# A change to a kernel

A Trainium2 kernel in Tile. Each change is traced through the code before it is run; then its result is given, and at the end why.

## The inputs

The reference program's inputs, by name, type and shape:

~~~text
x: float32 [8, 256, 256]
ctx_1024: float32 [8, 77, 256]
fside_Bx16xSxS2_0: float32 [8, 16, 256, 77]
fside_SxS2_0: float32 [256, 77]
mask_BxS2_bf0: bool [8, 77]
mask_BxS2_bk0: bool [8, 77]
L0_attn_W_in: float32 [1024, 256]
L0_attn_W_conv: float32 [512, 1, 4]
L0_attn_b_conv: float32 [512]
L0_attn_W_out: float32 [256, 512]
L0_attn_fA_log: float32 [512, 16]
L0_attn_fD: float32 [512]
L0_attn_fWx: float32 [96, 512]
L0_attn_fWdt: float32 [512, 64]
L0_attn_fbdt: float32 [512]
L0_attn_bA_log: float32 [512, 16]
L0_attn_bD: float32 [512]
L0_attn_bWx: float32 [96, 512]
L0_attn_bWdt: float32 [512, 64]
L0_attn_bbdt: float32 [512]
L0_xattn_ln_m_g: float32 [256]
L0_xattn_ln_m_b: float32 [256]
L0_xattn_ln_l_g: float32 [256]
L0_xattn_ln_l_b: float32 [256]
L0_xattn_Wq: float32 [256, 1024]
L0_xattn_Wkv: float32 [256, 2048]
L0_xattn_Wout: float32 [1024, 256]
L0_ffn_router_w: float32 [256, 8]
L0_ffn_router_b: float32 [8]
L0_ffn_sw1: float32 [256, 512]
L0_ffn_sb1: float32 [512]
L0_ffn_sw2: float32 [512, 256]
L0_ffn_sb2: float32 [256]
L0_ffn_rw1: float32 [8, 256, 512]
L0_ffn_rb1: float32 [8, 512]
L0_ffn_rw2: float32 [8, 512, 256]
L0_ffn_rb2: float32 [8, 256]
L1_attn_w_qkv: float32 [256, 768]
L1_attn_w_pre: float32 [16, 16]
L1_attn_w_post: float32 [16, 16]
L1_attn_w_out: float32 [256, 256]
L1_attn_b_out: float32 [256]
L1_xattn_Wq: float32 [256, 256]
L1_xattn_bq: float32 [256]
L1_xattn_Wk: float32 [256, 256]
L1_xattn_bk: float32 [256]
L1_xattn_Wv: float32 [256, 256]
L1_xattn_bv: float32 [256]
L1_xattn_Wo: float32 [256, 256]
L1_xattn_bo: float32 [256]
L1_ffn_Wq: float32 [4, 256, 256]
L1_ffn_bq: float32 [4, 256]
L1_ffn_Wk: float32 [4, 256, 256]
L1_ffn_bk: float32 [4, 256]
L1_ffn_Wv: float32 [4, 256, 256]
L1_ffn_bv: float32 [4, 256]
L1_ffn_Wg1: float32 [256, 128]
L1_ffn_bg1: float32 [128]
L1_ffn_Wg2: float32 [128, 4]
L1_ffn_bg2: float32 [4]
L1_ffn_Wo: float32 [256, 256]
L1_ffn_bo: float32 [256]
L2_attn_Wq: float32 [256, 256]
L2_attn_Wk: float32 [256, 256]
L2_attn_Wv: float32 [256, 256]
L2_attn_Wo: float32 [256, 256]
L2_xattn_ln_x_g: float32 [256]
L2_xattn_ln_x_b: float32 [256]
L2_xattn_ln_l_g: float32 [256]
L2_xattn_ln_l_b: float32 [256]
L2_xattn_q_gamma: float32 [64]
L2_xattn_k_gamma: float32 [64]
L2_xattn_W_q: float32 [256, 256]
L2_xattn_W_kv: float32 [256, 512]
L2_xattn_W_out: float32 [256, 256]
L2_xattn_b_out: float32 [256]
L2_ffn_k0: bool [512, 1024]
L2_ffn_k1: bool [1024, 1024]
L2_ffn_k2: bool [1024, 256]
L2_ffn_s0: float32 []
L2_ffn_s1: float32 []
L2_ffn_s2: float32 []
L3_attn_g1: float32 [256]
L3_attn_g2: float32 [256]
L3_attn_W_lin: float32 [256, 256]
L3_attn_b_lin: float32 [256]
L3_attn_W_conv: float32 [256, 256]
L3_attn_b_conv: float32 [256]
L3_attn_W_lin2: float32 [256, 256]
L3_attn_b_lin2: float32 [256]
L3_attn_Wa: float32 [256, 256]
L3_attn_ba: float32 [256]
L3_attn_Wx: float32 [256, 256]
L3_attn_bx: float32 [256]
L3_attn_Lam: float32 [256]
L3_attn_W1: float32 [256, 256]
L3_attn_b1: float32 [256]
L3_attn_W2: float32 [256, 256]
L3_attn_b2: float32 [256]
L3_attn_W3: float32 [256, 256]
L3_attn_b3: float32 [256]
L3_xattn_wq: float32 [256, 16, 64]
L3_xattn_wk: float32 [256, 16, 64]
L3_xattn_wv: float32 [256, 16, 64]
L3_xattn_wo: float32 [16, 64, 256]
L3_xattn_bo: float32 [256]
L3_ffn_w_up: float32 [1024, 256]
L3_ffn_w_down: float32 [256, 1024]
~~~

## The kernel

This version passes the check below. Parts that the changes do not touch are left out, as marked.

~~~python
from contextlib import ExitStack
import numpy as np
import concourse.bass as bass
import concourse.tile as tile
from concourse import mybir
F32 = mybir.dt.float32
U8 = mybir.dt.uint8
I32 = mybir.dt.int32
AF = mybir.ActivationFunctionType
ALU = mybir.AluOpType
AX = mybir.AxisListType
PSUM = bass.MemoryType.PSUM
DRAM = bass.MemoryType.DRAM
B, S, D = 8, 256, 256
C = 77
NB = 4
H = 16
BIG = 1e30
AHEAD = 4000
class Pack:
    def __init__(self):
        self.parts, self.at, self.n = [], {}, 0
    def add(self, name, a):
        a = np.asarray(a)
        shape = a.shape[1:]
        a = a.reshape(a.shape[0], -1)
        if a.shape[0] < 128:
            a = np.concatenate([a, np.zeros((128 - a.shape[0], a.shape[1]), a.dtype)], 0)
        self.at[name] = (self.n, shape)
        self.parts.append(a)
        self.n += a.shape[1]
    def mat(self, name, w):
        k, m = w.shape
        self.add(name, w.reshape(k // 128, 128, m).transpose(1, 0, 2))
    def col(self, name, v):
        self.add(name, v.reshape(-1, 128).T)
    def array(self):
        return np.ascontiguousarray(np.concatenate(self.parts, 1))
class View:
    def __init__(self, t, at):
        self.t, self.at = t, at
    def __getitem__(self, name):
        off, shape = self.at[name]
        n = int(np.prod(shape))
        v = self.t[:, off : off + n]
        if len(shape) == 2:
            v = v.rearrange("p (a b) -> p a b", a=shape[0])
        elif len(shape) == 3:
            v = v.rearrange("p (a b c) -> p a b c", a=shape[0], b=shape[1])
        return v
def constants():
# ... lines 52 to 71 left out
    k.add("row", p[:, None].astype(f))
    k.add("slots", np.broadcast_to(np.arange(32, dtype=f)[None, :], (128, 32)))
    k.add("slotrows", np.broadcast_to(np.arange(8, dtype=f)[None, :] * f(128), (128, 8)))
    for n in (8, 4):
# ... lines 76 to 78 left out
def apart(v, fill=0.0):
    w = np.zeros((*v.shape[:-1], H, 32), np.float32)
    w[..., :16] = v.reshape(*v.shape[:-1], H, 16)
    w[..., 16] = fill
    return w.reshape(*v.shape[:-1], H * 32)
def alibi():
    i, j = np.arange(128)[:, None], np.arange(128)[None, :]
    dist = np.concatenate([j - i, j + np.where(i < 64, 64, 128) - (i + 128)], 1)
    mask = np.where((dist <= 0) & (dist >= -64), 0, -BIG).astype(np.float32)
    slope = (2.0 ** (-(np.arange(H) + 1) * (8.0 / H))).astype(np.float32)
    return (dist.astype(np.float32)[:, None, :] * slope[None, :, None] + mask[:, None, :]).astype(np.float32)
def swap_halves(w):
    k, m = w.shape
    return w.reshape(k, m // 16, 2, 8)[:, :, ::-1, :].reshape(k, m)
def layout(a):
    arrays, at = {}, {}
    def put(name, pack):
        arrays[name], at[name] = pack.array(), pack.at
    def rows(name, *pairs):
        place, n = {}, 0
        for key, v in pairs:
            place[key] = (n, np.asarray(v).shape)
            n += np.asarray(v).size
        arrays[name] = np.concatenate([np.asarray(v).reshape(1, -1) for _, v in pairs], 1)
        at[name] = place
# ... lines 104 to 182 left out
    p.add("gq", np.tile(a[n + "q_gamma"], 2).reshape(128, 1))
    p.add("gk", np.tile(a[n + "k_gamma"], 2).reshape(128, 1))
# ... lines 185 to 211 left out
def pairs_of(t):
    return t.rearrange("p (b t) -> p b t", b=2)
class Base:
    def __init__(self, ctx, tc, d, at):
        self.tc, self.nc, self.d, self.at = tc, tc.nc, d, at
        nc = tc.nc
        const = ctx.enter_context(tc.tile_pool(name="const", bufs=1, side="left"))
        self.dram = ctx.enter_context(tc.tile_pool(name="dram", bufs=1, space=DRAM))
        n = d["consts"].shape[1]
        ct = const.tile([128, n], F32, name="consts")
        nc.sync.dma_start(ct, d["consts"])
        self.k = View(ct, at["consts"])
        self.neghalf = const.tile([128, 8], F32, name="neghalf")
# ... lines 225 to 227 left out
        for blk in range(NB):
            t = const.tile([128, 4, D], F32, name=f"x{blk}")
            nc.sync.dma_start(t, xd[:, 4 * blk : 4 * blk + 4, :])
            self.x.append(t)
class Net:
    def __init__(self, base, blks, side):
        self.base, self.blks, self.side = base, blks, side
        self.tc, self.nc, self.d, self.at = base.tc, base.nc, base.d, base.at
        self.k, self.neghalf = base.k, base.neghalf
        self.ident = self.k["ident"]
        self.turn = 0
    def scope(self, **psum):
        es = ExitStack()
        def pool(name, n, **kw):
            return es.enter_context(
                self.tc.tile_pool(name=f"{name}_{self.side}", bufs=n, side=self.side, reuse_waits="tile", **kw)
            )
        self.work = pool("work", 1)
        self.small = pool("small", 2)
        self.ps = {k: pool(k, n, space=PSUM) for k, n in psum.items()}
        return es
    def weights(self, i, split=1):
        src = self.d[f"w{i}"]
        n = src.shape[1]
        m = self.d[f"r{i}"].shape[1] if f"r{i}" in self.d and src.dtype != U8 else 0
        t = self.work.tile([128, n + m], src.dtype, name=f"w{i}")
        step = -(-n // split)
        for j in range(0, n, step):
            e = min(n, j + step)
            self.nc.sync.dma_start(t[:, j:e], src[:, j:e])
        w = View(t[:, :n], self.at[f"w{i}"])
        if not m:
            return w
        return w, self.row_biases(i, t[:, n : n + m])
    def row_biases(self, i, t):
        src = self.d[f"r{i}"]
        self.nc.sync.dma_start(t, src.to_broadcast([128, src.shape[1]]))
        return View(t, self.at[f"r{i}"])
    def context(self, kind, blk):
        t = self.work.tile([128, 2, 2 * C], F32, name="ctx_" + kind)
        self.nc.sync.dma_start(t, self.base.ctx[kind][:, :, 2 * blk * C : 2 * (blk + 1) * C])
        return t
    def bank(self, pool="mm"):
        return self.ps[pool].tile([128, 512], F32, name=pool, tag=pool)
    def copy(self, out, in_):
        self.turn = (self.turn + 1) % 3
        if self.turn:
            self.nc.scalar.copy(out, in_)
        else:
            self.nc.vector.tensor_copy(out, in_)
    def mms(self, out, pairs):
        pairs = list(pairs)
        for n, (lhs, rhs) in enumerate(pairs):
            self.nc.tensor.matmul(out, lhsT=lhs, rhs=rhs, start=n == 0, stop=n == len(pairs) - 1)
    def together(self, products):
        with self.tc.manual_schedule(engines={mybir.EngineType.PE}):
            for n, (out, lhs, rhs, start, stop, at) in enumerate(products):
                with self.tc.high_priority(offset=AHEAD) if n else ExitStack():
                    self.nc.tensor.matmul(out, lhsT=lhs, rhs=rhs, start=start, stop=stop, tile_position=at)
    def norm(self, srcs, out, rows=128):
        nc, n = self.nc, len(srcs)
        mv = self.small.tile([128, n, 2], F32, name="mv", tag=f"mv{n}")
        for i, s in enumerate(srcs):
            st = self.small.tile([128, 6], F32, name="st", tag="st")
            nc.vector.bn_stats(st[:rows], s)
            nc.vector.bn_aggr(mv[:rows, i, :], st[:rows])
        ve = self.small.tile([128, n], F32, name="ve", tag=f"ve{n}")
        nc.vector.tensor_scalar(ve[:rows], mv[:rows, :, 1], 1e-5, None, ALU.add)
        rs = self.small.tile([128, n], F32, name="rs", tag=f"rs{n}")
# ... lines 297 to 311 left out
                nc.vector.tensor_scalar(o, p, gain[:, kc : kc + 1], None, ALU.mult)
            else:
                nc.vector.tensor_scalar(o, p, gain[:, kc : kc + 1], bias[:, kc : kc + 1], ALU.mult, ALU.add)
    def x(self, blk, i):
        return self.base.x[blk][:, i, :]
    def normed(self, blk):
        xn = self.work.tile([128, 4, D], F32, name="xn")
        self.norm([self.x(blk, i) for i in range(4)], xn)
        return xn
    def normed_turned(self, blk, bufs=2):
        xn = self.normed(blk)
        xt = self.work.tile([128, 2, 512], F32, name="xt", bufs=bufs)
        self.turned(xn, [xt[:, kc, :] for kc in range(2)])
        return xt
    def add_rows(self, blk, bias):
        xs = self.base.x[blk]
        self.nc.gpsimd.tensor_tensor(xs, xs, bias.unsqueeze(1).to_broadcast([128, 4, D]), ALU.add)
    def add_product(self, blk, i, pairs):
        ps = self.bank()[:, :D]
        self.mms(ps, pairs)
        xs = self.x(blk, i)
        self.nc.vector.tensor_tensor(xs, ps, xs, ALU.add)
    def project(self, blk, b, ao, w):
        for i in range(2):
            self.add_product(
                blk, 2 * b + i, [(ao[:, c, i * 128 : i * 128 + 128], w[:, c, :]) for c in range(ao.shape[1])]
            )
    def reciprocal(self, v, n):
        r = self.small.tile([128, n], F32, name="rc", tag=f"rc{n}")
        self.nc.vector.reciprocal(r, v)
        return r
    def ranks(self, p, n, m, rank):
        nc = self.nc
        for i in range(n):
            mine = p[:, i, :].unsqueeze(2).to_broadcast([128, m, m])
            other = p[:, i, :].unsqueeze(1).to_broadcast([128, m, m])
            gt = self.small.tile([128, m, m], F32, name="gt", tag=f"gt{m}")
            eq = self.small.tile([128, m, m], F32, name="eq", tag=f"eq{m}")
            nc.vector.tensor_tensor(gt, other, mine, ALU.is_gt)
            nc.vector.tensor_tensor(eq, other, mine, ALU.is_equal)
            nc.vector.tensor_tensor(eq, eq, self.k[f"before{m}"].rearrange("p (a b) -> p a b", a=m), ALU.mult)
            nc.vector.tensor_tensor(gt, gt, eq, ALU.add)
            nc.vector.tensor_reduce(rank[:, i, :], gt, AX.X, ALU.add)
    def top2(self, p, n, m, of):
        rank = self.small.tile([128, n, m], F32, name="rank", tag=f"rank{m}")
        self.ranks(p, n, m, rank)
        w = self.small.tile([128, n, m], F32, name="top", tag=f"top{m}")
        self.nc.vector.scalar_tensor_tensor(w, rank, 1.5, of, ALU.is_lt, ALU.mult)
        return w
    def softmax_small(self, lg, n, m):
        nc = self.nc
        mx = self.small.tile([128, n], F32, name="smx", tag=f"smx{n}")
        nc.vector.tensor_reduce(mx, lg, AX.X, ALU.max)
        nc.vector.tensor_tensor(lg, lg, mx.unsqueeze(2).to_broadcast([128, n, m]), ALU.subtract)
        nc.scalar.activation(lg, lg, AF.Exp)
        sm = self.small.tile([128, n], F32, name="ssm", tag=f"ssm{n}")
        nc.vector.tensor_reduce(sm, lg, AX.X, ALU.add)
        r = self.reciprocal(sm, n)
        nc.vector.tensor_tensor(lg, lg, r.unsqueeze(2).to_broadcast([128, n, m]), ALU.mult)
def context(base):
    net = Net(base, range(NB), "left")
    nc = net.nc
    base.ctx = {kind: base.dram.tile([128, 2, B * C], F32, name="ctx_" + kind) for kind in ("raw", "nrm")}
    with net.scope(mm=4):
        rows = net.work.tile([C, B, D], F32, name="rows")
        nc.sync.dma_start(rows, net.d["ctx"].rearrange("b s c -> s b c"))
        z = net.work.tile([C, B, D], F32, name="z")
        net.norm([rows[:, b, :] for b in range(B)], z, rows=C)
        for src, kind in ((rows, "raw"), (z, "nrm")):
            dst = net.work.tile([128, 2, B * C], F32, name="turned_" + kind)
            for kc in range(2):
                for g in range(2):
                    ps = net.bank()
                    for j in range(4):
                        nc.tensor.transpose(
                            ps[:, j * C : j * C + C],
                            src[:, 4 * g + j, kc * 128 : kc * 128 + 128],
                            net.ident[:C, :C],
                        )
                    net.copy(dst[:, kc, g * 4 * C : (g + 1) * 4 * C], ps[:, : 4 * C])
            nc.sync.dma_start(base.ctx[kind], dst)
def ssm(net):
    nc = net.nc
    deep = 2 if net.side == "left" else 1
    with net.scope(mm=2, y=1):
        work = net.work
        w = net.weights(0, 3)
        neg_a, skip = {}, work.tile([128, 4], F32, name="skip")
        for d in "fb":
            e = work.tile([128, 4, 16], F32, name=f"nega_{d}")
            nc.scalar.activation(e, w[d + "A"], AF.Exp)
            nc.vector.tensor_scalar(e, e, -1.0, None, ALU.mult)
            neg_a[d] = e
        nc.vector.tensor_tensor(skip, w["fD"], w["bD"], ALU.add)
        for blk in net.blks:
            xt = net.normed_turned(blk, bufs=deep)
            u = work.tile([128, 4, 2, S], F32, name="u", bufs=deep)
            for c in range(4):
                ps = net.bank()
                net.mms(ps, [(w["W_in"][:, k, c * 128 : c * 128 + 128], xt[:, k, :]) for k in range(2)])
                u0 = work.tile([128, 2, 3 + S], F32, name="u0", bufs=2)
                nc.gpsimd.memset(u0[:, :, 0:3], 0.0)
                nc.scalar.copy(u0[:, :, 3:], pairs_of(ps))
                acc = work.tile([128, 2, S], F32, name="acc", bufs=2)
                nc.vector.tensor_scalar(
                    acc, u0[:, :, 0:S], w["conv"][:, c, 0:1], w["b_conv"][:, c : c + 1], ALU.mult, ALU.add
                )
                for k in range(1, 4):
                    nc.vector.scalar_tensor_tensor(
                        acc, u0[:, :, k : k + S], w["conv"][:, c, k : k + 1], acc, ALU.mult, ALU.add
                    )
                nc.scalar.activation(u[:, c], acc, AF.Silu)
                yield
            dbc, rows = {}, {}
            for d in "fb":
                ps = net.bank()
                net.mms(pairs_of(ps[:96]), [(w[d + "Wx"][:, c, :], u[:, c]) for c in range(4)])
                dbc[d] = work.tile([96, 512], F32, name="dbc_" + d, bufs=deep)
                nc.scalar.copy(dbc[d], ps[:96])
                rows[d] = net.base.dram.tile([32, 512], F32, name=f"rows{blk}{d}")
                nc.sync.dma_start(rows[d], dbc[d][64:96])
            yield
            for b in range(2):
                tok = slice(b * S, (b + 1) * S)
                y = [net.ps["y"].tile([128, 512], F32, name=f"y{c}") for c in range(2)]
                for d in "fb":
                    dl = work.tile([128, 4, S], F32, name="dl", bufs=2)
                    du = work.tile([128, 4, S], F32, name="du", bufs=2)
                    for c in range(0, 4, 2):
                        ps = net.bank()
                        for n in range(2):
                            cols = slice((c + n) * 128, (c + n) * 128 + 128)
                            net.mms(ps[:, n * S : (n + 1) * S], [(w[d + "Wdt"][:64, cols], dbc[d][:64, tok])])
                        nc.vector.tensor_tensor(
                            dl[:, c : c + 2, :],
                            pairs_of(ps),
                            w[d + "bdt"][:, c : c + 2].unsqueeze(2).to_broadcast([128, 2, S]),
                            ALU.add,
                        )
                    nc.vector.scalar_tensor_tensor(du, dl, -1.0, dl, ALU.mult, ALU.min)
                    nc.scalar.activation(du, du, AF.Exp)
                    nc.scalar.activation(du, du, AF.Ln, bias=1.0)
                    nc.vector.scalar_tensor_tensor(dl, dl, 0.0, du, ALU.max, ALU.add)
                    nc.gpsimd.tensor_tensor(du, dl, u[:, :, b], ALU.mult)
                    first = 0 if d == "f" else S - 1
                    nc.vector.memset(dl[:, :, first : first + 1], BIG)
                    order = slice(None) if d == "f" else slice(None, None, -1)
                    by_state = rows[d].rearrange("(k n) t -> n k t", k=2)
                    yield
                    for n in range(16):
                        if n % 2 == 0:
                            bc = work.tile([128, 2, 2, S], F32, name="rep", bufs=1 + deep)
                            for m in range(2):
                                nc.sync.dma_start(
                                    bc[:, m], by_state[n + m : n + m + 1, :, tok].to_broadcast([128, 2, S])
                                )
                        for c in range(2):
                            st = net.bank()
                            for m in range(2):
                                nc.scalar.activation(
                                    st[:, m * S : (m + 1) * S],
                                    dl[:, 2 * c + m, :],
                                    AF.Exp,
                                    scale=neg_a[d][:, 2 * c + m, n : n + 1],
                                )
                            both = [128, 2, S]
                            db = work.tile([128, 512], F32, name="db", bufs=3)
                            nc.gpsimd.tensor_tensor(
                                pairs_of(db),
                                du[:, 2 * c : 2 * c + 2, :],
                                bc[:, n % 2, 0, :].unsqueeze(1).to_broadcast(both),
                                ALU.mult,
                            )
                            nc.vector.tensor_tensor_scan(
                                st[:, order], st[:, order], db[:, order], 0.0, ALU.mult, ALU.add
                            )
                            hc = work.tile([128, 512], F32, name="hc", bufs=3)
                            nc.vector.tensor_tensor(
                                pairs_of(hc),
                                pairs_of(st),
                                bc[:, n % 2, 1, :].unsqueeze(1).to_broadcast(both),
                                ALU.mult,
                            )
                            nc.tensor.matmul(
                                y[c],
                                lhsT=net.ident,
                                rhs=hc,
                                start=d == "f" and n == 0,
                                stop=d == "b" and n == 15,
                            )
                            yield
                g = work.tile([128, 4, S], F32, name="g")
                for c in range(4):
                    nc.vector.scalar_tensor_tensor(
                        g[:, c, :],
                        u[:, c, b],
                        skip[:, c : c + 1],
                        y[c // 2][:, c % 2 * S : (c % 2 + 1) * S],
                        ALU.mult,
                        ALU.add,
                    )
                for c in range(0, 4, 2):
                    ps = net.bank()
                    for n in range(2):
                        cols = slice(512 + (c + n) * 128, 640 + (c + n) * 128)
                        net.mms(ps[:, n * S : (n + 1) * S], [(w["W_in"][:, k, cols], xt[:, k, tok]) for k in range(2)])
                    res = work.tile([128, 2, S], F32, name="res", bufs=deep)
                    nc.scalar.activation(res, pairs_of(ps), AF.Silu)
                    nc.vector.scalar_tensor_tensor(
                        g[:, c : c + 2, :], res, 0.5, g[:, c : c + 2, :], ALU.mult, ALU.mult
                    )
                net.project(blk, b, g, w["W_out"])
                yield
def joined(net, blk, w, names):
    nc = net.nc
    gm, bm, gl, bl = (w[k] for k in names)
    ctx = net.context("nrm", blk)
    xn = net.normed(blk)
    net.norm([xn[:, i, :] for i in range(4)], xn)
    kv = net.work.tile([128, 2, 2, C + S], F32, name="kv")
    net.turned(xn, [kv[:, kc, :, C:] for kc in range(2)], gl, bl)
    for kc in range(2):
        nc.vector.tensor_scalar(
            kv[:, kc, :, :C],
            ctx[:, kc, :].rearrange("p (b t) -> p b t", b=2),
            gm[:, kc : kc + 1],
            bm[:, kc : kc + 1],
            ALU.mult,
            ALU.add,
        )
    return kv
NK = C + S
CH = NK // 3
def perceive(net, c, q, k, v, mask, av):
    nc = net.nc
    pv = net.work.tile([CH, 2, 3, S], F32, name="pv", bufs=2)
    for i in range(2):
        sc = net.ps["sc"].tile([128, 2, 512], F32, name="sc")
        net.together(
            (
                sc[:, e, :NK],
                q[64 * e : 64 * e + 64, i * 128 : i * 128 + 128],
                k[64 * e : 64 * e + 64, :],
                True,
                True,
                (64 * e, 0),
            )
            for e in (1, 0)
        )
        if mask is not None:
            nc.vector.tensor_tensor(
                sc[:, :, :C], sc[:, :, :C], mask.unsqueeze(1).to_broadcast([128, 2, C]), ALU.add
            )
        nm = net.small.tile([128, 2], F32, name="pnm", tag="pnm", bufs=3)
        nc.vector.tensor_reduce(nm, sc[:, :, :NK], AX.X, ALU.max, negate=True)
        sm = net.small.tile([128, 2], F32, name="psm", tag="psm", bufs=3)
        ex = net.work.tile([128, 2, NK], F32, name="pex", bufs=2)
        for e in range(2):
            nc.scalar.activation(
                ex[:, e, :], sc[:, e, :NK], AF.Exp, bias=nm[:, e : e + 1], accum_out=sm[:, e : e + 1]
            )
        r = net.small.tile([128, 2], F32, name="prc", tag="prc", bufs=3)
        nc.vector.reciprocal(r, sm)
        for e in range(2):
            nc.vector.tensor_scalar(ex[:, e, :], ex[:, e, :], r[:, e : e + 1], None, ALU.mult)
        for e in range(2):
            pt = net.bank()
            for j in range(3):
                nc.tensor.transpose(pt[:CH, j * 128 : j * 128 + 128], ex[:, e, j * CH : (j + 1) * CH], net.ident)
            net.copy(pv[:, e, :, i * 128 : i * 128 + 128], pt[:CH, :384].rearrange("p (j t) -> p j t", j=3))
    net.together(
        (av[64 * e : 64 * e + 64, :], v[:, j, e * 64 : e * 64 + 64], pv[:, e, j, :], j == 0, j == 2, (0, 64 * e))
        for j in range(3)
        for e in (1, 0)
    )
def perceiver16(net):
    nc = net.nc
    with net.scope(mm=1, sc=1, av=1):
        w = net.weights(1, 4)
        for blk in net.blks:
            kv = joined(net, blk, w, ("ln_m_g", "ln_m_b", "ln_l_g", "ln_l_b"))
            yield
            for b in range(2):
                v = net.work.tile([CH, 3, 1024], F32, name="v")
                for n in range(2):
                    for j in range(3):
                        ps = net.bank()
                        net.mms(
                            ps[:CH],
                            [
                                (
                                    kv[:, kc, b, j * CH : (j + 1) * CH],
                                    w["Wkv"][:, kc, 1024 + n * 512 : 1536 + n * 512],
                                )
                                for kc in range(2)
                            ],
                        )
                        net.copy(v[:, j, n * 512 : n * 512 + 512], ps[:CH])
                        yield
                ao = net.work.tile([128, 8, S], F32, name="ao")
                for c in range(8):
                    cs = slice(c * 128, c * 128 + 128)
                    q = net.work.tile([128, S], F32, name="q", bufs=3)
                    k = net.work.tile([128, NK], F32, name="k", bufs=3)
                    ps = net.bank()[:, :S]
                    net.mms(ps, [(w["Wq"][:, kc, cs], kv[:, kc, b, C:]) for kc in range(2)])
                    nc.scalar.mul(q, ps, 0.125)
                    ps = net.bank()[:, :NK]
                    net.mms(ps, [(w["Wkv"][:, kc, cs], kv[:, kc, b, :]) for kc in range(2)])
                    net.copy(k, ps)
                    yield
                    if c % 2 == 0:
                        av = net.bank("av")
                    perceive(net, c, q, k, v[:, :, cs], None, pairs_of(av)[:, c % 2])
                    if c % 2 == 1:
                        net.copy(ao[:, c - 1 : c + 1, :], pairs_of(av))
                    yield
                net.project(blk, b, ao, w["Wo"])
                yield
def moe(net):
    nc = net.nc
    nt = 4 * len(net.blks)
    ns = 2 * nt + 7
    with net.scope(mm=2, o=2):
        es = net.work
        w, r = net.weights(2)
        table, results = net.base.slots[net.side]
        zero = es.tile([128, D], F32, name="zero")
        nc.gpsimd.memset(zero, 0.0)
        nc.sync.dma_start(
            table.rearrange("(s p) c -> p s c", p=128), zero.unsqueeze(1).to_broadcast([128, ns, D])
        )
        ones = es.tile([128, 128], F32, name="ones")
        nc.gpsimd.memset(ones, 1.0)
        probs = es.tile([128, nt, 8], F32, name="probs")
        rank = es.tile([128, nt, 8], F32, name="rank")
        top = es.tile([128, nt, 8], F32, name="top")
        xns, xts = [], []
        for n, blk in enumerate(net.blks):
            xn = es.tile([128, 4, D], F32, name="xn", bufs=len(net.blks))
            net.norm([net.x(blk, i) for i in range(4)], xn)
            xt = es.tile([128, 2, 512], F32, name="xt", bufs=len(net.blks))
            net.turned(xn, [xt[:, kc, :] for kc in range(2)])
            xns.append(xn)
            xts.append(xt)
            ps = net.bank()
            for i in range(4):
                net.mms(
                    ps[:, i * 8 : i * 8 + 8],
                    [(xt[:, kc, i * 128 : i * 128 + 128], w["router"][:, kc, :]) for kc in range(2)],
                )
            p = probs[:, 4 * n : 4 * n + 4, :]
            nc.vector.tensor_tensor(
                p,
                ps[:, :32].rearrange("p (i e) -> p i e", i=4),
                r["router_b"].unsqueeze(1).to_broadcast([128, 4, 8]),
                ALU.add,
            )
            net.softmax_small(p, 4, 8)
            net.ranks(p, 4, 8, rank[:, 4 * n : 4 * n + 4, :])
            net.add_rows(blk, r["sb2"])
            yield
        nc.vector.scalar_tensor_tensor(top, rank, 1.5, probs, ALU.is_lt, ALU.mult)
        rows, gate, which = places(net, nt, ns, ones, rank, probs)
        spread = []
        for t in range(nt):
            for k in range(2):
                spread.append(
                    nc.gpsimd.indirect_dma_start(
                        table,
                        bass.IndirectOffsetOnAxis(ap=rows[:, k, t : t + 1], axis=0),
                        xns[t // 4][:, t % 4, :],
                        None,
                    )
                )
        apart_from_each_other(net, spread)
        yield
        def shared(n):
            blk, xt = net.blks[n], xts[n]
            h = es.tile([128, 4, 512], F32, name="h")
            for c in range(4):
                ps = net.bank()
                net.mms(ps, [(w["sw1"][:, kc, c * 128 : c * 128 + 128], xt[:, kc, :]) for kc in range(2)])
                nc.scalar.activation(h[:, c, :], ps, AF.Gelu, bias=w["sb1"][:, c : c + 1])
                yield
            for i in range(4):
                pairs = [(h[:, c, i * 128 : i * 128 + 128], w["sw2"][:, c, :]) for c in range(4)]
                o = net.bank("o")
                nc.tensor.transpose(o[:8, 256:384], top[:, 4 * n + i, :], net.ident)
                tw = es.tile([8, 128], F32, name="tw", bufs=2)
                nc.vector.tensor_copy(tw, o[:8, 256:384])
                pairs.append((tw, w["rb2"][:8, :]))
                net.mms(o[:, :D], pairs)
                xs = net.x(blk, i)
                nc.vector.tensor_tensor(xs, o[:, :D], xs, ALU.add)
                yield
        for n in range(len(net.blks)):
            yield from shared(n)
        for s in range(ns):
            we = es.tile([128, 2052], F32, name="we", bufs=3)
            nc.gpsimd.indirect_dma_start(
                we, None, net.d["experts"], bass.IndirectOffsetOnAxis(ap=which[:, s : s + 1], axis=0)
            )
            w1 = we[:, :1024].rearrange("p (k m) -> p k m", k=2)
            w2 = we[:, 1024:2048].rearrange("p (k m) -> p k m", k=4)
            xs = es.tile([128, D], F32, name="xs", bufs=3)
            read_after(net, nc.sync.dma_start(xs, table[s * 128 : s * 128 + 128, :]), spread)
            ps = net.bank()
            for kc in range(2):
                nc.tensor.transpose(ps[:, kc * 128 : kc * 128 + 128], xs[:, kc * 128 : kc * 128 + 128], net.ident)
            xt = es.tile([128, 2, 128], F32, name="xst", bufs=2)
            nc.vector.tensor_copy(xt, ps[:, :256].rearrange("p (k t) -> p k t", k=2))
            ps = net.bank()
            h = es.tile([128, 4, 128], F32, name="hs", bufs=2)
            for c in range(4):
                cols = slice(c * 128, c * 128 + 128)
                net.mms(ps[:, cols], [(w1[:, kc, cols], xt[:, kc, :]) for kc in range(2)])
            for c in range(4):
                nc.scalar.activation(
                    h[:, c, :], ps[:, c * 128 : c * 128 + 128], AF.Gelu, bias=we[:, 2048 + c : 2049 + c]
                )
            yield
            o = net.bank("o")[:, :D]
            net.mms(o, [(h[:, c, :], w2[:, c, :]) for c in range(4)])
            ys = es.tile([128, D], F32, name="ys", bufs=2)
            net.copy(ys, o)
            nc.sync.dma_start(results[s * 128 : s * 128 + 128, :], ys)
            yield
        for t in range(nt):
            xs = net.x(net.blks[t // 4], t % 4)
            for k in range(2):
                got = es.tile([128, D], F32, name="got", bufs=4)
                nc.gpsimd.indirect_dma_start(
                    got, None, results, bass.IndirectOffsetOnAxis(ap=rows[:, k, t : t + 1], axis=0)
                )
                nc.vector.scalar_tensor_tensor(xs, got, gate[:, k, t : t + 1], xs, ALU.mult, ALU.add)
            yield
def places(net, nt, ns, ones, rank, probs):
    nc, es, k = net.nc, net.work, net.k
    sel = es.tile([128, 2, nt, 8], F32, name="sel")
    for n in range(2):
        nc.vector.tensor_scalar(sel[:, n], rank, float(n), None, ALU.is_equal)
    cum = es.tile([128, nt + 1, 8], F32, name="cum")
    nc.vector.memset(cum[:, 0, :], 0.0)
    for t in range(nt):
        nc.vector.scalar_tensor_tensor(cum[:, t + 1, :], rank[:, t, :], 1.5, cum[:, t, :], ALU.is_lt, ALU.add)
    mine = es.tile([128, nt, 8], F32, name="mine")
    nc.vector.tensor_scalar(mine, rank, 1.5, None, ALU.is_lt)
    ps = net.bank()
    flat = lambda v: v.rearrange("p t e -> p (t e)")
    net.mms(ps[:, : nt * 8], [(k["ahead"], flat(mine)), (ones, flat(cum[:, :nt, :]))])
    net.mms(ps[:, nt * 8 : nt * 8 + 8], [(ones, cum[:, nt, :])])
    cube = [128, 8, 8]
    t = es.tile(cube, F32, name="cube")
    count = es.tile([128, 3, 8], F32, name="count")
# ... lines 767 to 781 left out
    pos = es.tile([128, nt, 8], F32, name="pos")
# ... lines 783 to 790 left out
    gate = es.tile([128, 2, nt], F32, name="gate")
    at = es.tile([128, 2, nt], F32, name="at")
    rows = es.tile([128, 2, nt], I32, name="rows")
    each = es.tile([128, 2, nt, 8], F32, name="each")
# ... lines 795 to 798 left out
    nc.vector.tensor_tensor(count[:, 2, :], count[:, 2, :], count[:, 1, :], ALU.add)
    wide = [128, ns, 8]
    past = es.tile(wide, F32, name="past")
    nc.vector.tensor_tensor(
        past,
        k["slots"][:, :ns].unsqueeze(2).to_broadcast(wide),
        count[:, 2, :].unsqueeze(1).to_broadcast(wide),
        ALU.is_ge,
    )
    expert = es.tile([128, ns], F32, name="expert")
# ... lines 809 to 811 left out
    which = es.tile([128, ns], I32, name="which")
    nc.vector.tensor_copy(which, expert)
    return rows, gate, which
def apart_from_each_other(net, writes):
    key = f"spread_{net.side}"
    for ins in writes:
        net.tc.add_to_no_dep_group(key, ins.ins)
        net.tc.declare_no_dep(ins.ins, group=key, reason="rows of their own")
def read_after(net, read, writes):
    for ins in writes:
        net.tc.add_manual_dep(
            read.ins,
            ins.ins.name,
            mybir.DependencyInfo(mybir.DependencyClass.Sync, mybir.DependencyReason.DATA),
            reason="written by it",
        )
def roped(net, xt, w, rot, c0, out):
    nc = net.nc
    both = [128, 2, S]
    for c in range(2):
        cols = slice(c0 + c * 128, c0 + c * 128 + 128)
        t = out[:, c, :]
        s = net.work.tile([128, 512], F32, name="rope_s", bufs=2)
# ... lines 835 to 841 left out
def talking(net):
    nc = net.nc
    with net.scope(mm=1, sc=1, pt=1, o=1):
        work = net.work
        w, r = net.weights(3, 2)
        for blk in net.blks:
# ... lines 848 to 850 left out
            q = work.tile([128, 2, 512], F32, name="q", bufs=2)
            k = work.tile([128, 2, 512], F32, name="k", bufs=2)
# ... lines 853 to 856 left out
            v = work.tile([128, 4, D], F32, name="v", bufs=2)
# ... lines 858 to 862 left out
            for b in range(2):
                tok = slice(b * S, (b + 1) * S)
                o = net.bank("o")
                for h in range(H):
                    qs = work.tile([128, 2, S], F32, name="qs", bufs=2)
# ... lines 868 to 877 left out
                    nm = net.small.tile([128, 2], F32, name="nm", tag="nm", bufs=3)
                    nc.vector.tensor_reduce(nm, pairs_of(sc), AX.X, ALU.max, negate=True)
                    ex = work.tile([128, 2, S], F32, name="ex", bufs=2)
                    sm = net.small.tile([128, 2], F32, name="sm", tag="sm", bufs=3)
# ... lines 882 to 889 left out
                    rc = net.small.tile([128, 2], F32, name="rc", tag="rc", bufs=3)
# ... lines 891 to 893 left out
                    vh = work.tile([128, 2, D], F32, name="vh", bufs=2)
# ... lines 895 to 907 left out
                    pv = work.tile([128, 2, S], F32, name="pv", bufs=2)
# ... lines 909 to 920 left out
                ao = work.tile([128, 2, S], F32, name="ao", bufs=2)
# ... lines 922 to 924 left out
def by_parity(net, out, ps, bias, scale):
    for e in range(2):
        net.nc.vector.tensor_scalar(out[e], ps, bias, scale[:, e : e + 1], ALU.add, ALU.mult)
def flags(net, name):
    nc = net.nc
    raw = net.work.tile([128, B * C], U8, name=name + "_raw")
    nc.sync.dma_start(raw, net.d[name].to_broadcast([128, B * C]))
    m = net.work.tile([128, B, C], F32, name=name)
    nc.vector.tensor_copy(m.rearrange("p b c -> p (b c)"), raw)
    return m
def one_parity(t, e):
    return t.rearrange("p (h e d) -> p h e d", e=2, d=16)[:, :, e, :]
def zeroed(net, shape, name, n=2):
    ts = [net.work.tile(shape, F32, name=f"{name}{i}") for i in range(n)]
    for t in ts:
        net.nc.gpsimd.memset(t, 0.0)
    return ts
def biased(net):
    nc = net.nc
    with net.scope(mm=1, sc=2, av=1):
        work = net.work
# ... lines 946 to 949 left out
        for blk in net.blks:
            ctx = net.context("raw", blk)
            kt = work.tile([128, 2, 2 * C], F32, name="kt", bufs=2)
# ... lines 953 to 959 left out
            q = work.tile([128, 2, 2, 512], F32, name="q")
# ... lines 961 to 965 left out
            for b in range(2):
# ... lines 967 to 974 left out
                bias = work.tile([128, 2, C], F32, name="bias", bufs=2)
# ... lines 976 to 978 left out
                pv = [work.tile([C, 8, S], F32, name="pv", bufs=2) for c in range(2)]
                for i in range(2):
                    s = work.tile([128, 16, C], F32, name="s", bufs=2)
# ... lines 982 to 1026 left out
                ao = work.tile([128, 2, S], F32, name="ao", bufs=2)
# ... lines 1028 to 1030 left out
def softmax_heads(net, s):
    nc = net.nc
    every = [128, 16, C]
    mx = net.small.tile([128, 16], F32, name="mx16", tag="mx16")
    nc.vector.tensor_reduce(mx, s, AX.X, ALU.max)
    nc.gpsimd.tensor_tensor(s, s, mx.unsqueeze(2).to_broadcast(every), ALU.subtract)
    nc.scalar.activation(s, s, AF.Exp)
    sm = net.small.tile([128, 16], F32, name="sm16", tag="sm16")
    nc.vector.tensor_reduce(sm, s, AX.X, ALU.add)
    rc = net.reciprocal(sm, 16)
    nc.gpsimd.tensor_tensor(s, s, rc.unsqueeze(2).to_broadcast(every), ALU.mult)
def turned_heads(net, s, outs):
    for g in range(4):
        pt = net.bank()
        for j in range(4):
            net.nc.tensor.transpose(pt[:C, j * 128 : j * 128 + 128], s[:, 4 * g + j, :], net.ident)
        n = g % 2 * 4
        net.copy(outs[g // 2][:, n : n + 4, :], pt[:C, :].rearrange("p (h t) -> p h t", h=4))
def routed(net):
    nc = net.nc
    with net.scope(mm=1, sc=2, av=1):
        work = net.work
# ... lines 1053 to 1057 left out
        for blk in net.blks:
# ... lines 1059 to 1061 left out
            pool = net.small.tile([128, 2, 2], F32, name="pooled", tag="pooled")
# ... lines 1063 to 1067 left out
            g1 = net.small.tile([128, 2], F32, name="g1", tag="g1")
# ... lines 1069 to 1072 left out
            lg = net.small.tile([128, 2, 4], F32, name="lg", tag="lg")
# ... lines 1074 to 1079 left out
            ones = net.small.tile([128, 2, 4], F32, name="gex", tag="gex")
            mx = net.small.tile([128, 2], F32, name="gmx", tag="gmx")
# ... lines 1082 to 1085 left out
            sm = net.small.tile([128, 2], F32, name="gsm", tag="gsm")
# ... lines 1087 to 1090 left out
            for b in range(2):
                tok = slice(b * S, (b + 1) * S)
                mix = {}
                for name in ("Wk", "Wq", "Wv", "bq", "bk", "bv"):
# ... lines 1095 to 1099 left out
                    else:
                        o = m = work.tile([128, part.shape[2]], F32, name="m_" + name)
                        parts = [part[:, e, :] for e in range(4)]
                    if name in ("Wv", "bv"):
                        nc.gpsimd.tensor_scalar(o, parts[0], gw[:, b, 0:1], None, ALU.mult)
                        for e in range(1, 4):
                            t = work.tile([128, part.shape[2]], F32, name="m_part")
# ... lines 1107 to 1115 left out
                q = work.tile([128, 4, S], F32, name="q")
                k = work.tile([128, 4, S], F32, name="k")
# ... lines 1118 to 1180 left out
                turned = work.tile([128, 4, S], F32, name="avt", bufs=2)
                for c in range(0, 4, 2):
                    av = net.bank("av")
                    for n in range(2):
                        pv = []
                        for g0 in range(0, 4, 2):
# ... lines 1187 to 1202 left out
                            for g in range(2):
                                t = work.tile([128, 2, S], F32, name="pv", bufs=6)
# ... lines 1205 to 1228 left out
def normalized(net, t):
# ... lines 1230 to 1235 left out
    rc = net.small.tile([128, 32], F32, name="rc32", tag="rc32")
    nc.vector.reciprocal(rc, ps[:, :32])
    wide = net.work.tile([128, 32, 32], F32, name="rcw")
# ... lines 1239 to 1249 left out
def windowed(net):
    nc = net.nc
    G = S // 64
    with net.scope(mm=1, sc=2, av=1):
        work = net.work
        w = net.weights(6, 2)
        bias = work.tile([128, H, S], F32, name="alibi")
        nc.sync.dma_start(bias, net.d["alibi"].rearrange("p (h s) -> p h s", h=H))
        v = zeroed(net, [128, 3, 2, D], "v", 1)[0]
        for blk in net.blks:
            xt = net.normed_turned(blk, bufs=1)
            yield
            q = work.tile([128, 2, 512], F32, name="q")
            k = work.tile([128, 2, 512], F32, name="k")
# ... lines 1264 to 1266 left out
            qp = work.tile([128, 2, 2, 512], F32, name="qp")
# ... lines 1268 to 1270 left out
            for b in range(2):
# ... lines 1272 to 1278 left out
                kg = work.tile([128, 2, H, G], F32, name="kg")
                xg = work.tile([128, 2, H, G], F32, name="xg")
# ... lines 1281 to 1291 left out
                vg = work.tile([H * G, D], F32, name="vg")
# ... lines 1293 to 1295 left out
                for c in range(2):
                    pv = []
                    parts = ((0, 128, 0, 0), (128, 64, 64, 0), (192, 64, 128, 64))
                    for hf in range(2):
# ... lines 1300 to 1316 left out
                        ex = work.tile([128, 4, 2, 128], F32, name="ex", bufs=2)
# ... lines 1318 to 1323 left out
                        nm = net.small.tile([128, 4, 2], F32, name="wnm", tag="wnm")
                        nc.vector.tensor_reduce(nm, ex, AX.X, ALU.max, negate=True)
                        sm = net.small.tile([128, 4, 2], F32, name="wsm", tag="wsm")
# ... lines 1327 to 1335 left out
                        rc = net.small.tile([128, 4, 2], F32, name="wrc", tag="wrc")
# ... lines 1337 to 1339 left out
                        for n in range(0, 4, 2):
# ... lines 1341 to 1345 left out
                            t = work.tile([128, 2, S], F32, name="pv", bufs=5)
# ... lines 1347 to 1366 left out
                ao = work.tile([128, 2, S], F32, name="ao", bufs=2)
                net.copy(ao, pairs_of(av))
                pgt = work.tile([H * G, S], F32, name="pgt")
                for i in range(2):
# ... lines 1371 to 1373 left out
                    pg = work.tile([128, H, G], F32, name="pg", bufs=2)
# ... lines 1375 to 1386 left out
def head_norm(net, ps, out, gain):
    nc = net.nc
    n = ps.shape[1]
    raw = net.work.tile([128, NK], F32, name="hn_raw", bufs=2)
    sq = net.work.tile([128, NK], F32, name="hn_sq", bufs=2)
# ... lines 1392 to 1399 left out
def perceiver4(net):
    nc = net.nc
    with net.scope(mm=1, sc=1, av=1):
        work = net.work
# ... lines 1404 to 1406 left out
        gq = net.small.tile([128, 1], F32, name="gq", tag="gq")
        nc.vector.tensor_scalar(gq, w["gq"], 0.125, None, ALU.mult)
        for blk in net.blks:
# ... lines 1410 to 1412 left out
            for b in range(2):
                q = work.tile([128, 2, S], F32, name="q", bufs=2)
                k = work.tile([128, 2, NK], F32, name="k", bufs=2)
# ... lines 1416 to 1424 left out
                v = work.tile([CH, 3, D], F32, name="v", bufs=2)
# ... lines 1426 to 1430 left out
                ao = work.tile([128, 2, S], F32, name="ao", bufs=2)
# ... lines 1432 to 1439 left out
def signs(net):
    nc = net.nc
    with net.scope(mm=3, o=1):
        work = net.work
        r = net.row_biases(8, net.small.tile([128, 3], F32, name="r8", tag="r8"))
        sc = net.small.tile([128, 3], F32, name="scales", tag="scales")
# ... lines 1446 to 1448 left out
        w0 = work.tile([128, 2, 1024], F32, name="sw0")
        w1 = work.tile([128, 8, 1024], F32, name="sw1")
        w2 = work.tile([128, 8, D], F32, name="sw2")
# ... lines 1452 to 1458 left out
        for blk in net.blks:
            xt = net.normed_turned(blk, bufs=1)
            yield
            for b in range(2):
                h0 = work.tile([128, 8, S], F32, name="h0")
                h1 = work.tile([128, 8, S], F32, name="h1")
# ... lines 1465 to 1480 left out
def row_rms(net, src, out, least, eps):
    nc = net.nc
    ss = net.small.tile([128, 4], F32, name="rss", tag="rss")
    junk = net.work.tile([128, D], F32, name="rjunk")
    for i in range(4):
        nc.scalar.activation(junk, src[:, i, :], AF.Square, accum_out=ss[:, i : i + 1])
    inverse_rms(net, ss, D, least, eps)
    for i in range(4):
        nc.vector.tensor_scalar(out[:, i, :], src[:, i, :], ss[:, i : i + 1], None, ALU.mult)
def inverse_rms(net, ss, n, least, eps):
    nc = net.nc
    half = net.small.tile([128, 4], F32, name="rhalf", tag="rhalf")
    nc.vector.tensor_scalar(half, net.neghalf[:, :4], -1.0, None, ALU.mult)
    nc.vector.tensor_scalar(ss, ss, 1.0 / n, None, ALU.mult)
    nc.gpsimd.tensor_tensor(ss, ss, half, ALU.pow)
    nc.vector.tensor_scalar(ss, ss, least, eps, ALU.max, ALU.add)
    nc.vector.reciprocal(ss, ss)
def recurrent(net):
    nc = net.nc
    with net.scope(mm=3, o=1):
        work = net.work
        w, r = net.weights(9, 2)
        la = net.small.tile([128, 2], F32, name="la", tag="la")
        t = net.small.tile([128, 2], F32, name="lat", tag="lat")
# ... lines 1505 to 1510 left out
        def dense(name, bias, src, out, func=None):
            for c in range(2):
                ps = net.bank()
                net.mms(ps, [(w[name][:, kc, c * 128 : c * 128 + 128], src[:, kc, :]) for kc in range(2)])
                if func is None:
                    nc.vector.tensor_scalar(out[:, c, :], ps, w[bias][:, c : c + 1], None, ALU.add)
                else:
                    nc.scalar.activation(out[:, c, :], ps, func, bias=w[bias][:, c : c + 1])
        def fresh(name, bufs=1):
            return work.tile([128, 2, 512], F32, name=name, bufs=bufs)
        for blk in net.blks:
            y0 = net.normed(blk)
            xn = work.tile([128, 4, D], F32, name="xr")
            row_rms(net, y0, xn, 1e-12 / 16, 0.0)
            xt = work.tile([128, 2, 512], F32, name="xt")
# ... lines 1526 to 1552 left out
            res = work.tile([128, 4, D], F32, name="res")
# ... lines 1554 to 1559 left out
            xn = work.tile([128, 4, D], F32, name="xr")
            row_rms(net, res, xn, 1e-12 / 16, 0.0)
            xs = net.base.x[blk]
            nc.gpsimd.tensor_tensor(xs, xs, res, ALU.add)
            net.add_rows(blk, r["b3"])
            xm = work.tile([128, 2, 512], F32, name="xt")
# ... lines 1566 to 1579 left out
def crossed(net):
    nc = net.nc
    with net.scope(mm=1, sc=1, av=1):
        work = net.work
        w, r = net.weights(10, 4)
        for blk in net.blks:
            ctx = net.context("raw", blk)
            kt = work.tile([128, 8, 2 * C], F32, name="kt")
# ... lines 1588 to 1595 left out
            for b in range(2):
                tok = slice(b * S, (b + 1) * S)
                v = work.tile([C, 1024], F32, name="v")
# ... lines 1599 to 1606 left out
                ao = work.tile([128, 8, S], F32, name="ao")
                for hf in range(2):
                    q = work.tile([128, 4, S], F32, name="q", bufs=2)
# ... lines 1610 to 1616 left out
                    pv = work.tile([C, 8, S], F32, name="pv", bufs=2)
                    for i in range(2):
                        every = [128, 8, C]
                        s = work.tile(every, F32, name="s", bufs=2)
                        sc = net.ps["sc"].tile([128, 2, 512], F32, name="sc")
# ... lines 1622 to 1634 left out
                        mx = net.small.tile([128, 2, 4], F32, name="mx8", tag="mx8", bufs=3)
# ... lines 1636 to 1643 left out
                        sm = net.small.tile([128, 8], F32, name="sm8", tag="sm8", bufs=3)
# ... lines 1645 to 1679 left out
def ternary(net):
    nc = net.nc
    with net.scope(mm=3, o=1):
        work = net.work
        w = net.weights(11, 2)
        ones = work.tile([128, 128], F32, name="ones")
        nc.gpsimd.memset(ones, 1.0)
        quant = []
        for name in ("up", "down"):
# ... lines 1689 to 1691 left out
            s = net.small.tile([128, 1], F32, name="tsum", tag="tsum")
# ... lines 1693 to 1695 left out
            th = net.small.tile([128, 2], F32, name="thr", tag="thr")
            nc.vector.tensor_scalar(th[:, 0:1], ps, 1.0 / (128 * n), 0.5, ALU.mult, ALU.mult)
            nc.vector.tensor_scalar(th[:, 1:2], th[:, 0:1], -1.0, None, ALU.mult)
            low = work.tile([128, n], F32, name="low")
            wt = work.tile([128, n], F32, name="q_" + name)
# ... lines 1701 to 1707 left out
        for blk in net.blks:
            y0 = net.normed(blk)
            xn = work.tile([128, 4, D], F32, name="xr")
            row_rms(net, y0, xn, 0.0, 1e-8)
            xt = work.tile([128, 2, 512], F32, name="xt")
            net.turned(xn, [xt[:, kc, :] for kc in range(2)])
            yield
            h = work.tile([128, 8, 512], F32, name="h")
            sums = net.bank("o")
            for c in range(8):
# ... lines 1718 to 1720 left out
                sq = work.tile([128, 512], F32, name="sq", bufs=2)
# ... lines 1722 to 1732 left out
            ss = net.small.tile([128, 4], F32, name="hss", tag="hss")
# ... lines 1734 to 1741 left out
LAYERS = (ssm, perceiver16, moe, talking, biased, routed, windowed, perceiver4, signs, recurrent, crossed, ternary)
SHARE = (620, 300, 150, 300, 80, 140, 140, 120, 170, 110, 160, 100)
def steps_of(layer, blks):
    per = {
        ssm: 1 * (4 + 1 + 2 * (2 * (1 + 32) + 1)),
# ... lines 1747 to 1757 left out
    }
    return per[layer] * len(blks)
def thread(base, blks, side, run, speed):
    net, t = Net(base, blks, side), 0.0
    for n in run:
        layer = LAYERS[n]
        dt = SHARE[n] / speed / steps_of(layer, blks)
        for _ in layer(net):
            t += dt
            yield t
def build(tc, d, at, out, run=range(12)):
    with ExitStack() as ctx:
        base = Base(ctx, tc, d, at)
        context(base)
        base.slots = {
            side: [base.dram.tile([23 * 128, D], F32, name=f"{name}_{side}") for name in ("slots", "results")]
            for side in ("left", "right")
        }
        lag = 1.01 * SHARE[run[0]]
        total = sum(SHARE[n] for n in run)
        threads = [
            [0.0, 0, thread(base, (0, 1), "left", run, 1.0)],
            [lag, 1, thread(base, (2, 3), "right", run, total / max(total - lag, 1.0))],
        ]
        while threads:
# ... lines 1783 to 1790 left out
        for blk in range(NB):
            tc.nc.sync.dma_start(od[:, 4 * blk : 4 * blk + 4, :], base.x[blk])
def kernel(**inputs):
    import concourse.bacc as _bacc
# ... lines 1795 to 1797 left out
    d = {
        k: nc.dram_tensor(f"in_{k}", v.shape, mybir.dt.from_np(v.dtype), kind="ExternalInput").ap()
        for k, v in arrays.items()
    }
    out = nc.dram_tensor("out", (B, S, D), F32, kind="ExternalOutput").ap()
# ... lines 1803 to 1807 left out
~~~

## The check

Each version is built for the chip and then run in the instruction-level simulator with its race detector on. The run must end, and the outputs must be finite and agree with the reference within bounds. A version can fail by a data race, a semaphore race, a deadlock, NaN or inf, wrong values, a read of memory that it has not written, or a refusal by the build. The simulator fills memory that was never written with NaN and refuses most reads of bytes that still belong to an earlier tile. Tile gives a tile its slot at its first write; tiles of one tag take their slots in the order in which the code first writes them, while other ready work may be reordered; a deadlock over slots is found when the kernel is built.

## Change 1, to the kernel above

~~~diff
--- before.py
+++ after.py
@@ -636,11 +636,6 @@
         es = net.work
         w, r = net.weights(2)
         table, results = net.base.slots[net.side]
-        zero = es.tile([128, D], F32, name="zero")
-        nc.gpsimd.memset(zero, 0.0)
-        nc.sync.dma_start(
-            table.rearrange("(s p) c -> p s c", p=128), zero.unsqueeze(1).to_broadcast([128, ns, D])
-        )
         ones = es.tile([128, 128], F32, name="ones")
         nc.gpsimd.memset(ones, 1.0)
         probs = es.tile([128, nt, 8], F32, name="probs")
~~~

### Trace

1. The diff has one hunk, in `moe`. It removes the work tile `zero` [128, 256], its gpsimd memset, and the sync-queue DMA that writes `zero`, broadcast over `ns`, to all rows of the DRAM tile `table` (`slots_left` or `slots_right`). No other buffer, bank, tag or index changes.

2. Sizes. Each side has two blocks, so `nt = 4 * len(net.blks)` is 8 and `ns = 2 * nt + 7` is 23. `table` has 23*128 = 2944 rows of 256 floats, and the removed DMA covered rows 0 to 2943. Space only falls: 1 KiB per partition of `zero` is gone.

3. Is `zero` used elsewhere in the printed code of `moe`? The later tiles are `ones`, `probs`, `rank`, `top`, `xn`, `xt`, `h`, `tw`, `we`, `xs`, `xst`, `hs`, `ys` and `got`. None names `zero`, so no undefined name results.

4. Who writes `table` now? Only `nc.gpsimd.indirect_dma_start(table, IndirectOffsetOnAxis(ap=rows[:, k, t : t + 1], axis=0), xns[t // 4][:, t % 4, :], None)` does. At t=0, k=0 it writes 128 rows, at t=4 the same from the second block, and at t=7, k=1 the last 128. That is 8*2 = 16 DMAs of 128 rows, at most 2048 distinct rows. `declare_no_dep` is given the reason "rows of their own", which agrees with 2048 distinct rows.

5. Who reads it? `nc.sync.dma_start(xs, table[s * 128 : s * 128 + 128, :])` runs for s = 0 to 22. At s=0 it reads rows 0 to 127, at s=11 rows 1408 to 1535, at s=22 rows 2816 to 2943. All 2944 rows are read and no branch skips a slot. At least 2944 - 2048 = 896 rows are therefore read with no writer, whatever the routing.

6. Could another layer or tile have filled those rows? `slots_{side}` is made in `build` from the DRAM pool with `bufs=1` under its own name. The other printed uses of `base.slots` are only the unpacking in `moe`, and `results` is a separate tile. Left and right have separate tables. Parts of `places` are left out, but `table` is not passed to it, so a write of these rows hidden there is unlikely.

7. Does ordering change? The scatters formerly came behind the zero fill; with the fill gone they have no earlier writer of these bytes. `read_after` adds a Sync dependency from each `xs` load to all 16 entries of `spread`. The Trainium skill's DMA page says that a DMA reading what another wrote must wait for its completion semaphore, and these edges provide that wait. The scatters touch distinct rows, so the page's warning on repeated indices in one scatter is met. No race is opened.

8. Do the unwritten rows matter if nobody gathers their results? The final gather uses `rows[:, k, t : t + 1]`, the same indices as the scatter, so padding rows of `results` are not fetched. That protects the outputs only if each row stays on its own. The unwritten bytes are nevertheless loaded into `xs`, then used by `nc.tensor.transpose(ps[:, kc * 128 : kc * 128 + 128], xs[:, ...], net.ident)`, where tokens are on the contracted partitions. Next they reach the `w1` matmul, Gelu, the `w2` matmul and `ys`. The skill's tensor engine page gives the transpose as `in.T @ identity`; if that is evaluated as products, NaN times 0 would also spoil the real tokens of a part-filled tile. A pass-through transpose would keep it to padding columns. In either case a never-written read has already occurred at the load.

9. Can slot s=22 be real data for some routing? Eight experts with each group rounded up to 128 rows can need at most 2048 + 8*127 rows, bounded by 23 tiles. Padding fills the difference; it is not token data. The count of 896 unowned rows therefore stands in every case.

10. Weighing. Names, space, ordering and slots hold. The certain fault on every schedule is the `xs` load of `table` rows that neither a scatter nor any fill wrote. The unwritten bytes hold NaN, so the report could also be worded as NaN. The read of unwritten DRAM comes first, and the forecast is that failure.

Verdict before the run: it reads memory that it has not written, or goes out of bounds (chance of passing: 4 in 100).

### Result

The version produced NaN or inf.

~~~text
NonfiniteError: slots_left_178 has 26368 nan elements, 80.46875%
~~~

## Why change 1 failed

Another version passed the same check. Against the failing version:

~~~diff
--- before.py
+++ after.py
@@ -430,6 +430,14 @@
                 nc.scalar.copy(dbc[d], ps[:96])
                 rows[d] = net.base.dram.tile([32, 512], F32, name=f"rows{blk}{d}")
                 nc.sync.dma_start(rows[d], dbc[d][64:96])
+            if blk == net.blks[0]:
+                table = net.base.slots[net.side][0]
+                ns = table.shape[0] // 128
+                zero = work.tile([128, D], F32, name="zero")
+                nc.gpsimd.memset(zero, 0.0)
+                nc.sync.dma_start(
+                    table.rearrange("(s p) c -> p s c", p=128), zero.unsqueeze(1).to_broadcast([128, ns, D])
+                )
             yield
             for b in range(2):
                 tok = slice(b * S, (b + 1) * S)
~~~

`table` (`slots_left` or `slots_right`) has 23 * 128 = 2944 rows. After the change only the 16 indirect scatters of 128 rows write it, at most 2048 rows. The loop `for s in range(ns)` still loads every row with `nc.sync.dma_start(xs, table[s * 128 : s * 128 + 128, :])`. The message fits one such load: 26368 is 80.46875% of 32768 = 128 * 256, so 103 of 128 rows are NaN and 25 were scattered. It is likely a part-filled expert tile; the message names the tensor, not the instruction.

In the original kernel the removed memset and broadcast DMA wrote all the rows first. The repair restores that fill in `ssm`, in the first block of each side. With `range(12)`, each thread traces `ssm` before `moe` on the same side's table, so the later scatters overwrite zeros. All 23 tiles are covered, so this cures the unwritten read.

The rule that unwritten memory holds NaN comes from the check's description. A chip would read leftover bytes. Padding results appear not to be gathered, though the index arithmetic is left out. Whether a NaN there would spoil real tokens depends on the identity transpose: the Trainium skill's TensorE page gives `out = in.T @ identity` without saying how NaN passes. Harm on a chip is unclear, not run.

The trace in hindsight. The forecast was right about the cause; the checker worded the unwritten read as NaN in `slots_left_178`, a form that step 10 allowed for. Step 5 decided it, with at least 2944 - 2048 = 896 unowned rows, and the message's 103 NaN rows in one 128-row tile agree. Steps 4 and 7 take distinct scatter rows from the reason "rows of their own", and step 8 takes the unused padding from indices built in the partly left-out `places`; the result tests neither. Step 8's question about NaN in the transpose stays open, because the message names the table itself and shows nothing downstream.

To carry over. When an initial fill of a DRAM scatter table is removed or moved, compare the rows the scatters can write with the rows later loads read, padding included, and find the write that covers the rest.
